# A change to a kernel

A Trainium2 kernel in raw Bass. Each change is traced through the code before it is run; then its result is given, and at the end why.

## The inputs

From the reference program:

~~~python
kernel_name = 'mk_recurrent_d4_jaxref_r8_d2b47d'
~~~

The reference program's inputs, by name, type and shape:

~~~text
L0_attn_x: float32 [4, 512, 128]
L0_attn_Wk: float32 [128, 128]
L0_attn_Wq: float32 [128, 128]
L0_attn_Wv: float32 [128, 128]
L0_attn_Wa: float32 [128, 128]
L0_attn_Wb: float32 [128, 128]
L0_ffn_Wg: float32 [128, 8]
L0_ffn_We: float32 [8, 128, 128]
L0_ffn_be: float32 [8, 128]
L1_attn_Wq: float32 [128, 1024]
L1_attn_Wk: float32 [128, 1024]
L1_attn_Wv: float32 [128, 1024]
L1_attn_Wo: float32 [1024, 128]
L1_attn_bo: float32 [128]
L1_ffn_router_W: float32 [128, 15]
L1_ffn_router_b: float32 [15]
L1_ffn_sW1: float32 [128, 128]
L1_ffn_sb1: float32 [128]
L1_ffn_sW2: float32 [128, 128]
L1_ffn_sb2: float32 [128]
L1_ffn_eW1: float32 [15, 128, 128]
L1_ffn_eb1: float32 [15, 128]
L1_ffn_eW2: float32 [15, 128, 128]
L1_ffn_eb2: float32 [15, 128]
L2_attn_Wk: float32 [128, 128]
L2_attn_Wq: float32 [128, 128]
L2_attn_Wv: float32 [128, 128]
L2_attn_Wo: float32 [128, 128]
L2_attn_bo: float32 [128]
L2_attn_kln_g: float32 [8]
L2_attn_kln_b: float32 [8]
L2_attn_qln_g: float32 [8]
L2_attn_qln_b: float32 [8]
L2_ffn_Wq: float32 [4, 128, 128]
L2_ffn_bq: float32 [4, 128]
L2_ffn_Wk: float32 [4, 128, 128]
L2_ffn_bk: float32 [4, 128]
L2_ffn_Wv: float32 [4, 128, 128]
L2_ffn_bv: float32 [4, 128]
L2_ffn_Wg1: float32 [128, 128]
L2_ffn_bg1: float32 [128]
L2_ffn_Wg2: float32 [128, 4]
L2_ffn_bg2: float32 [4]
L2_ffn_Wo: float32 [128, 128]
L2_ffn_bo: float32 [128]
L3_attn_Wq: float32 [128, 128]
L3_attn_Wk: float32 [128, 128]
L3_attn_Wv: float32 [128, 128]
L3_attn_Wo: float32 [128, 128]
L3_attn_b_o: float32 [128]
L3_attn_rel_k_emb: float32 [65, 8]
L3_attn_rel_v_emb: float32 [65, 8]
L3_ffn_up: float32 [8, 256, 128]
L3_ffn_gate: float32 [8, 256, 128]
L3_ffn_down: float32 [8, 128, 256]
L3_ffn_router: float32 [8, 128]
L3_ffn_w_up_s: float32 [256, 128]
L3_ffn_w_gate_s: float32 [256, 128]
L3_ffn_w_down_s: float32 [128, 256]
~~~

## The kernel

This version passes the check below. Parts that the changes do not touch are left out, as marked.

~~~python
import concourse.bass as bass
from concourse import mybir
from contextlib import ExitStack
import numpy as np
B, S, D = 4, 512, 128
NTT = S // 128
EPS = 1e-5
L1_HEADS, L1_DH = 16, 64
HEADS, DH = 16, 8
L1_EXPERTS = 16
L0_EXPERTS = 8
L3_EXPERTS, L3_HID = 9, 256
MAX_REL = 32
BAND = 127
WIN = 96
A_ROW = 224
GROW = 32
NPARTS = 3
STACK = NPARTS * NPARTS * DH
NEG = -1e30
class Steps:
    def __init__(self, eng, sem):
        self.eng, self.sem, self.n = eng, sem, 0
    def add(self, ins):
        ins.then_inc(self.sem, 1)
        self.n += 1
    def settle(self):
        self.eng.wait_ge(self.sem, self.n)
class Jobs:
    def __init__(self, banks, filled, emptied, jobs):
        self.banks, self.filled, self.emptied = banks, filled, emptied
        self.names = [n for n, _ in jobs]
        self.engines = [e for _, e in jobs]
    def bank(self, name):
        return self.banks[self.names.index(name) % len(self.banks)]
    def n_filled(self, name):
        return self.names.index(name) + 1
    def n_emptied(self, j):
        return self.emptied[self.engines[j]], self.engines[:j + 1].count(self.engines[j])
    def wait_free(self, pe, name):
        j = self.names.index(name) - len(self.banks)
        if j >= 0:
            pe.wait_ge(*self.n_emptied(j))
    def wait_filled(self, eng, name):
        eng.wait_ge(self.filled, self.n_filled(name))
    def wait_emptied(self, eng, name):
        eng.wait_ge(*self.n_emptied(self.names.index(name)))
    def wait_all_free(self, pe):
        for e in sorted(set(self.engines)):
            pe.wait_ge(self.emptied[e], self.engines.count(e))
def build(nc, T, out):
    f32, bf16 = mybir.dt.float32, mybir.dt.bfloat16
    ALU, ACT, AX = mybir.AluOpType, mybir.ActivationFunctionType, mybir.AxisListType
    ctx = ExitStack()
    with ctx:
        def sb(name, shape, dt=f32):
            return ctx.enter_context(nc.sbuf_tensor(name, shape, dt))
# ... lines 58 to 65 left out
        tri = sb("tri", [128, 15, 15])
        arena = sb("arena", [128, 32768], bf16)
        arena_f = arena[:, :].bitcast(f32)
        pt = sb("pt", [128, 4, NTT, S])
        pt_f = pt[:, :, :, :].rearrange("p a b c -> p (a b c)")
# ... lines 71 to 75 left out
        acc_f = acc[:, :, :].rearrange("p t d -> p (t d)")
        tmp = sb("tmp", [128, 2, NTT, D])
        ctx_raw = sb("ctx_raw", [128, S])
        ctx_n = sb("ctx_n", [128, 2, S])
        v_pad = sb("v_pad", [128, NTT, HEADS, GROW])
        negmax = sb("negmax", [128, 64])
        rowsum = sb("rowsum", [128, 64])
        ln_st = sb("ln_st", [128, NTT, 6])
        ln_mv = sb("ln_mv", [128, NTT, 2])
        ln_rs = sb("ln_rs", [128, NTT])
        minus_half = sb("minus_half", [128, 1])
        lg = sb("lg", [128, NTT, 16])
        ex = sb("ex", [128, NTT, 16])
        gate = sb("gate", [128, NTT, 16])
        rank = sb("rank", [128, NTT, 16])
        red = sb("red", [128, NTT])
        small = sb("small", [128, 64])
        def ps(name):
            return ctx.enter_context(nc.psum_tensor(name, [128, 512], f32))
        bank_s = [ps(f"bank_s{i}") for i in range(3)]
        bank_t = [ps(f"bank_t{i}") for i in range(2)]
        bank_v = ps("bank_v")
        bank_m = [ps(f"bank_m{i}") for i in range(2)]
        bank_o = bank_m[1]
        score_banks = bank_s + bank_m[0:1]
        kept = {}
        for n in ("loaded", "w0", "w1", "w2", "w3", "consts", "stored", "go0", "go1", "go2", "go3",
                  "causal_set", "v_set", "zeroed", "half_set", "v3_set"):
            kept[n] = ctx.enter_context(nc.semaphore(n))
        s_esent = [ctx.enter_context(nc.semaphore(f"s_esent{i}")) for i in range(2)]
        s_askew = [ctx.enter_context(nc.semaphore(f"s_askew{i}")) for i in range(2)]
        SENT, SKEWED = 16 * 4 * NTT // 2, 16 * HEADS // 2
        cleared = {}
        def sem(name):
            cleared[name] = ctx.enter_context(nc.semaphore(name))
            return cleared[name]
        fin, s_resumed = sem("fin"), sem("s_resumed")
        s_dve, s_act, s_pool = sem("s_dve"), sem("s_act"), sem("s_pool")
        s_var, s_rstd, s_xn = sem("s_var"), sem("s_rstd"), sem("s_xn")
        a_fill, a_act, a_dve = sem("a_fill"), sem("a_act"), sem("a_dve")
        f_fill, f_act, f_dve = sem("f_fill"), sem("f_act"), sem("f_dve")
        r_fill, r_dve = sem("r_fill"), sem("r_dve")
        r2_fill, r2_dve = sem("r2_fill"), sem("r2_dve")
        s_gate, s_lgsub, s_exp, s_acc, s_silu, s_e1 = (sem(n) for n in
                                                      ("s_gate", "s_lgsub", "s_exp", "s_acc", "s_silu", "s_e1"))
        att = {}
        for i in range(2):
            att[i] = {n: sem(f"{n}_{i}") for n in ("scored", "maxed", "exped", "turned", "ev_dve", "ev_act",
                                                   "pv", "craw", "inverted", "projected")}
        s_final = sem("s_final")
        s_round, s_rest, s_sent, s_pooled, s_mixed, s_normed, s_hvar, s_hrstd, s_again, s_taken = (sem(n) for n in (
            "s_round", "s_rest", "s_sent", "s_pooled", "s_mixed", "s_normed", "s_hvar", "s_hrstd", "s_again", "s_taken"))
        (s_qkept, s_offsets, s_tanh, s_aturned, s_amasked, s_band, s_bmasked, s_numer, s_normal, r_act) = (
            sem(n) for n in ("s_qkept", "s_offsets", "s_tanh", "s_aturned", "s_amasked", "s_band", "s_bmasked",
                             "s_numer", "s_normal", "r_act"))
# ... lines 131 to 137 left out
        def iterations(eng, go):
            return eng.Fori(0, B)
        def meet(eng, go, b):
            eng.drain().then_inc(fin, 1)
            eng.wait_ge(go, b + 1)
        def meet_sync(sp, go, b):
            meet(sp, go, b)
            sp.sem_inc(s_resumed, 1)
            sp.wait_ge(s_resumed, 1)
        def meet_and_clear(pool, go, b, others=4):
            pool.drain()
            pool.wait_ge(fin, others)
            pool.sem_clear(clear_range)
            pool.drain().then_inc(go, 1)
            pool.wait_ge(go, b + 1)
        def x_of(b):
            return x_all[:, bass.ds(b, 1), :, :].rearrange("p b t d -> p (b t) d")
        def flat(t3):
            return t3.rearrange("p t d -> p (t d)")
        def bank3(bank):
            return bank[:, :].rearrange("p (t d) -> p t d", t=NTT)
        def layer_norm(dve, b, d):
            x = x_of(b)
            for t in range(NTT):
                d.add(dve.bn_stats(ln_st[:, t, :], x[:, t, :]))
            d.settle()
            for t in range(NTT):
                dve.bn_aggr(ln_mv[:, t, :], ln_st[:, t, :]).then_inc(s_var, 1)
            dve.wait_ge(s_var, NTT)
            dve.wait_ge(s_rstd, 1)
            for t in range(NTT):
                dve.tensor_scalar(xn[:, t, :], x[:, t, :], ln_mv[:, t, 0:1], ln_rs[:, t:t + 1],
                                  ALU.subtract, ALU.mult).then_inc(s_xn, 1)
        def inverse_deviation(pool):
            pool.wait_ge(s_var, NTT)
            pool.tensor_scalar(ln_rs[:, :], ln_mv[:, :, 1], EPS, None, ALU.add).then_inc(s_pool, 1)
            pool.wait_ge(s_pool, 1)
            pool.tensor_tensor(ln_rs[:, :], ln_rs[:, :], minus_half[:, 0:1].to_broadcast([128, NTT]), ALU.pow
                               ).then_inc(s_rstd, 1)
        def turn_xn(pe, A):
            for t in range(NTT):
                pe.wait_ge(s_xn, t + 1)
                last = pe.transpose(A.bank("X")[:, t * 128:(t + 1) * 128], xn[:, t, :], ident[:, :])
            last.then_inc(A.filled, 1)
        def evac(eng, A, name, dst, src=None, scale=None):
            A.wait_filled(eng, name)
            src = A.bank(name)[:, :] if src is None else src
            if eng is nc.scalar or A.engines[A.names.index(name)] == "act":
                ins = nc.scalar.activation(dst, src, ACT.Copy, scale=1.0 if scale is None else scale)
            elif scale is None:
                ins = nc.vector.tensor_copy(dst, src)
            else:
                ins = nc.vector.tensor_scalar(dst, src, scale, None, ALU.mult)
            ins.then_inc(A.emptied[A.engines[A.names.index(name)]], 1)
        def project(pe, A, name, w, rhs, n=S):
            A.wait_free(pe, name)
            pe.matmul(A.bank(name)[:, 0:n], w, rhs, start=True, stop=True).then_inc(A.filled, 1)
        def token_products(pe, A, name, rhs, width, lhs=None, bias=None):
            A.wait_free(pe, name)
            lhs = xnT if lhs is None else lhs
            for t in range(NTT):
                o = A.bank(name)[:, t * width:(t + 1) * width]
                last = pe.matmul(o, lhs[:, t * 128:(t + 1) * 128], rhs, start=True, stop=bias is None)
                if bias is not None:
                    last = pe.matmul(o, ones_row[0:1, :], bias, start=False, stop=True)
            last.then_inc(A.filled, 1)
        def top_k(dve, d, logits, T_, E, k, mask, cmp_a, cmp_b):
# ... lines 205 to 219 left out
        def shifted(dve, d, logits, T_, E):
            d.add(dve.tensor_reduce(red[:, 0:T_], logits, AX.X, ALU.max))
            d.settle()
            dve.tensor_tensor(ex[:, 0:T_, 0:E], logits, red[:, 0:T_].unsqueeze(2).to_broadcast([128, T_, E]),
                              ALU.subtract).then_inc(s_lgsub, 1)
        def exp_logits(act, T_, E):
            act.wait_ge(s_lgsub, 1)
            act.activation(ex[:, 0:T_, 0:E], ex[:, 0:T_, 0:E], ACT.Exp).then_inc(s_exp, 1)
        def gates(dve, d, T_, E, of_all):
            d.settle()
            dve.wait_ge(s_exp, 1)
            d.add(dve.tensor_tensor(gate[:, 0:T_, 0:E], ex[:, 0:T_, 0:E], gate[:, 0:T_, 0:E], ALU.mult))
            d.settle()
            d.add(dve.tensor_reduce(red[:, 0:T_], (ex if of_all else gate)[:, 0:T_, 0:E], AX.X, ALU.add))
            d.settle()
            d.add(dve.reciprocal(red[:, 0:T_], red[:, 0:T_]))
            d.settle()
            dve.tensor_tensor(gate[:, 0:T_, 0:E], gate[:, 0:T_, 0:E],
                              red[:, 0:T_].unsqueeze(2).to_broadcast([128, T_, E]), ALU.mult).then_inc(s_gate, 1)
        def gated(dve, F, e, first=0):
            F.wait_filled(dve, f"Y{e}")
            if e - 1 - first > 0:
                dve.wait_ge(s_acc, e - 1 - first)
            dst = acc[:, :, :] if e < first else tmp[:, e % 2]
            dve.tensor_tensor(dst, bank3(F.bank(f"Y{e}")), gate[:, :, e:e + 1].to_broadcast([128, NTT, D]),
                              ALU.mult).then_inc(F.emptied["dve"], 1)
        def add_up(pool, F, es, base):
            for i, e in enumerate(es):
                F.wait_emptied(pool, f"Y{e}")
                if i:
                    pool.wait_ge(s_acc, i)
                elif base is not None:
                    F.wait_emptied(pool, base)
                pool.tensor_tensor(acc[:, :, :], acc[:, :, :], tmp[:, e % 2], ALU.add).then_inc(s_acc, 1)
        def silu_tanh(act, n):
            act.wait_ge(s_acc, n)
            act.activation(flat(tmp[:, 0]), acc_f, ACT.Tanh, scale=0.5).then_inc(s_e1, 1)
        def silu(dve, d):
            dve.wait_ge(s_e1, 1)
            dve.scalar_tensor_tensor(acc_f, flat(tmp[:, 0]), 1.0, acc_f, ALU.add, ALU.mult).then_inc(s_silu, 1)
            dve.wait_ge(s_silu, 1)
        def residual(dve, d, b, src):
            d.add(dve.scalar_tensor_tensor(tmp[:, 1], src, 0.5, acc[:, :, :], ALU.mult, ALU.mult))
            d.settle()
            x = x_of(b)
            dve.tensor_tensor(x, x, tmp[:, 1], ALU.add).then_inc(s_final, 1)
        class Attention:
            LAG = 3
            def __init__(self, which, per_group, R, scores, pv, wo, blocks=lambda k: NTT, heads=HEADS):
                self.s = att[which]
                self.heads, self.per_group, self.R = heads, per_group, R
                self.scores, self.pv_products, self.wo, self.blocks = scores, pv, wo, blocks
                self.nt = heads * NTT
                self.groups = heads // per_group
                self.per = per_group * NTT
                self.steps = self.nt + 10
            def wait_copied(self, eng, k):
                eng.wait_ge(self.s["ev_dve" if k % 2 == 0 else "ev_act"], k // 2 + 1)
            def at(self, tau, after):
                g, r = divmod(tau - after - self.LAG - (self.per - 1), self.per)
                return g if r == 0 and 0 <= g < self.groups else None
            def copy_tile(self, eng, k):
                h, i = divmod(k, NTT)
                n = self.blocks(k)
                eng.wait_ge(self.s["turned"], k + 1)
                if h >= 4:
                    eng.wait_ge(self.s["pv"], (h - 4) // self.per_group + 1)
                dst = pt[:, h % 4, 0:n, i * 128:(i + 1) * 128]
                src = bank_t[k % 2][:, 0:n * 128].rearrange("p (j i) -> p j i", j=n)
                if k % 2 == 0:
                    nc.vector.tensor_copy(dst, src).then_inc(self.s["ev_dve"], 1)
                else:
                    nc.scalar.activation(dst, src, ACT.Copy).then_inc(self.s["ev_act"], 1)
            def spread_sums(self, pe, g, bank):
                rows = 128 // self.per_group
                for i in range(NTT):
                    for m in range(self.per_group):
                        k = (self.per_group * g + m) * NTT + i
                        last = pe.matmul(bank[rows * m:rows * m + rows, i * 128:(i + 1) * 128],
                                         rowsum[:, k:k + 1].to_broadcast([128, rows]), ident[:, :],
                                         start=True, stop=True, skip_group_check=True)
                return last
# ... lines 302 to 337 left out
            def act(self, act):
                s = self.s
                for tau in range(self.steps):
# ... lines 341 to 352 left out
                    if g is not None:
                        act.wait_ge(s["pv"], g + 1)
                        if g >= 1:
                            self.R.wait_emptied(act, f"R{g - 1}")
                        act.activation(ctx_raw[:, :], bank_v[:, :], ACT.Copy).then_inc(s["craw"], 1)
            def dve(self, dve):
                s = self.s
                for tau in range(self.steps):
                    if tau < self.nt:
                        dve.wait_ge(s["scored"], tau + 1)
                        n = self.blocks(tau) * 128
                        dve.tensor_reduce(negmax[:, tau:tau + 1], score_banks[tau % 4][:, 0:n], AX.X, ALU.max,
                                          negate=True).then_inc(s["maxed"], 1)
                    k = tau - self.LAG
                    if 0 <= k < self.nt and k % 2 == 0:
# ... lines 368 to 405 left out
        def loads_sync(sp):
            sp.dma_start(x_all[:, :, :, :].rearrange("p b t d -> p (b t) d"),
                         T["x"].rearrange("b (t p) d -> p (b t) d", p=128)).then_inc(kept["loaded"], 16)
            for n in ("ident", "causal", "tri", "ones_row"):
                dst = {"ident": ident, "causal": causal_f, "tri": tri, "ones_row": ones_row}[n]
                sp.dma_start(dst[tuple(slice(None) for _ in dst.shape)], T[n]).then_inc(kept["consts"], 16)
            for key, spec in (("w0", spec0), ("w1", spec1), ("w2", spec2)):
                for n, _ in spec:
                    sp.dma_start(w[n], T[n]).then_inc(kept[key], 16)
        def wait_weights(eng, key, n):
            eng.wait_ge(kept[key], 16 * n)
# ... lines 417 to 419 left out
        L0F = lambda: Jobs(bank_s + bank_t, f_fill, {"act": f_act, "dve": f_dve},
                           [("B", "dve")] + [(f"Y{e}", "dve") for e in range(L0_EXPERTS)])
        q0, k0, ak0, v0 = (arena_f[:, i * S:(i + 1) * S] for i in range(4))
        u0 = arena_f[:, 4 * S:5 * S].rearrange("p (j d) -> p j d", j=NTT)
        gT = ctx_raw
        def l0_scores(pe, k, bank):
            return pe.matmul(bank[:, :], q0[:, k * 128:(k + 1) * 128], ak0, start=True, stop=True)
        def l0_attention():
            return Attention(0, 1, None, l0_scores, None, None, heads=1)
        def layer0_tensor(pe):
            wait_weights(pe, "consts", 4)
            wait_weights(pe, "w0", len(spec0))
            with iterations(pe, 0) as b:
                A, F, M = L0A(), L0F(), l0_attention()
# ... lines 434 to 478 left out
        def layer0_scalar(act):
            wait_weights(act, "consts", 4)
            with iterations(act, 0) as b:
                A, F, M = L0A(), L0F(), l0_attention()
# ... lines 483 to 500 left out
        def layer0_vector(dve):
            wait_weights(dve, "loaded", 1)
            wait_weights(dve, "consts", 4)
            dve.tensor_copy(ident_b[:, :], ident[:, :])
            dve.tensor_copy(causal_b[:, :], causal_f[:, :]).then_inc(kept["causal_set"], 1)
            with iterations(dve, 0) as b:
                A, F, M = L0A(), L0F(), l0_attention()
                d = Steps(dve, s_dve)
                layer_norm(dve, b, d)
                E = L0_EXPERTS
# ... lines 511 to 523 left out
                for tau in range(NTT + 2):
                    if tau < NTT:
                        dve.wait_ge(s["scored"], tau + 1)
                        dve.tensor_reduce(negmax[:, tau:tau + 1], bank_s[tau % 3][:, :], AX.X, ALU.max,
                                          negate=True).then_inc(s["maxed"], 1)
                    if tau >= 2 and tau % 2 == 0:
                        M.copy_tile(dve, tau - 2)
                silu(dve, d)
                dve.wait_ge(s["pv"], 1)
                dve.wait_ge(s["exped"], NTT)
                d.add(dve.reciprocal(rowsum[:, 0:NTT], rowsum[:, 0:NTT]))
                d.settle()
                d.add(dve.tensor_tensor(tmp[:, 0], bank3(bank_v),
                                        rowsum[:, 0:NTT].unsqueeze(2).to_broadcast([128, NTT, D]), ALU.mult))
                d.settle()
                residual(dve, d, b, tmp[:, 0])
                meet(dve, kept["go0"], b)
        def layer0_gpsimd(pool):
            pool.memset(minus_half[:, :], -0.5).then_inc(kept["half_set"], 1)
            pool.wait_ge(kept["half_set"], 1)
            with iterations(pool, 0) as b:
                F = L0F()
                inverse_deviation(pool)
                add_up(pool, F, range(L0_EXPERTS), "B")
                meet_and_clear(pool, kept["go0"], b, others=3)
        QK1 = [f"{m}{c}" for c in range(8) for m in "QK"]
        L1A = lambda: Jobs(bank_m, a_fill, {"act": a_act, "dve": a_dve},
                           [("X", "act"), ("LG", "dve")]
                           + [(n, "act" if n[0] == "Q" else "dve") for n in QK1]
                           + [(f"V{t}{i}", "dve" if i else "act") for t in range(NTT) for i in range(2)]
                           + [("GT", "dve")])
        L1F = lambda: Jobs(bank_s + bank_t, f_fill, {"act": f_act, "dve": f_dve},
                           [("B", "dve"), ("H0", "act")]
                           + [j for e in range(L1_EXPERTS)
                              for j in ([(f"H{e + 1}", "act")] if e + 1 < L1_EXPERTS else []) + [(f"Y{e}", "dve")]])
        L1R = lambda: Jobs([bank_v], r_fill, {"dve": r_dve}, [(f"R{g}", "dve") for g in range(8)])
        q1 = arena_f[:, 0:8 * S].rearrange("p (c s) -> p c s", c=8)
        k1 = arena_f[:, 8 * S:16 * S].rearrange("p (c s) -> p c s", c=8)
        v1 = arena_f[:, 16 * S:24 * S].rearrange("p (t n) -> p t n", t=NTT)
        hid = pt[:, 0]
        def l1_scores(pe, k, bank):
            h, i = divmod(k, NTT)
            p = 64 * (h % 2)
            return pe.matmul(bank[:, :], q1[p:p + 64, h // 2, i * 128:(i + 1) * 128], k1[p:p + 64, h // 2, :],
                             start=True, stop=True)
        def l1_pv(pe, g):
            for j in range(NTT):
                for m in range(2):
                    h = 2 * g + m
                    last = pe.matmul(bank_v[64 * m:64 * m + 64, :], v1[:, j, h * 64:(h + 1) * 64], pt[:, h % 4, j, :],
                                     start=(j == 0), stop=(j == NTT - 1), skip_group_check=True)
            return last
        def l1_attention():
            return Attention(0, 2, L1R(), l1_scores, l1_pv, w["w1_o"])
        def layer1_tensor(pe):
            wait_weights(pe, "w1", len(spec1))
            with iterations(pe, 1) as b:
                A, F, M = L1A(), L1F(), l1_attention()
                turn_xn(pe, A)
                A.wait_emptied(pe, "X")
                token_products(pe, A, "LG", w["w1_r"], 15, bias=w["w1_rb"])
                for n in QK1:
                    c = int(n[1:])
                    project(pe, A, n, w["w1_qkv"][:, "QK".index(n[0]), c * 128:(c + 1) * 128], xnT[:, :])
                for t in range(NTT):
                    for i in range(2):
                        A.wait_free(pe, f"V{t}{i}")
                        pe.matmul(A.bank(f"V{t}{i}")[:, :], xnT[:, t * 128:(t + 1) * 128],
                                  w["w1_qkv"][:, 2, i * 512:(i + 1) * 512], start=True, stop=True
                                  ).then_inc(A.filled, 1)
                pe.wait_ge(s_gate, 1)
                A.wait_free(pe, "GT")
                for t in range(NTT):
                    last = pe.transpose(A.bank("GT")[0:16, t * 128:(t + 1) * 128], gate[:, t, :], ident[:, :])
                last.then_inc(A.filled, 1)
                A.wait_emptied(pe, "GT")
                token_products(pe, F, "B", w["w1_eb2"], D, lhs=gT[0:16])
                project(pe, F, "H0", w["w1_e1"][:, 0, :], xnT[:, :])
                for e in range(L1_EXPERTS):
                    if e + 1 < L1_EXPERTS:
                        project(pe, F, f"H{e + 1}", w["w1_e1"][:, e + 1, :], xnT[:, :])
                    F.wait_emptied(pe, f"H{e}")
                    token_products(pe, F, f"Y{e}", w["w1_e2"][:, e, :], D, lhs=hid[:, e % 4, :])
                F.wait_all_free(pe)
                A.wait_all_free(pe)
                M.pe(pe)
                for t in range(NTT):
                    last = pe.matmul(bank_o[:, t * 128:(t + 1) * 128], ones_row[0:1, :], w["w1_bo"],
                                     start=False, stop=True, skip_group_check=True)
                last.then_inc(M.s["projected"], 1)
                meet(pe, kept["go1"], b)
        def layer1_scalar(act):
            wait_weights(act, "w1", len(spec1))
            with iterations(act, 1) as b:
                A, F, M = L1A(), L1F(), l1_attention()
                evac(act, A, "X", xnT[:, :])
                for n in QK1:
                    if n[0] == "Q":
                        evac(act, A, n, q1[:, int(n[1:]), :], scale=L1_DH ** -0.5)
                    if n == "Q1":
                        exp_logits(act, NTT, 15)
                for t in range(NTT):
                    evac(act, A, f"V{t}0", v1[:, t, 0:512])
                for e in range(L1_EXPERTS):
                    if e >= 4:
                        F.wait_filled(act, f"Y{e - 4}")
                    F.wait_filled(act, f"H{e}")
                    act.activation(hid[:, e % 4, :], F.bank(f"H{e}")[:, :], ACT.Relu, bias=w["w1_eb1"][:, e:e + 1]
                                   ).then_inc(F.emptied["act"], 1)
                silu_tanh(act, L1_EXPERTS)
                M.act(act)
                meet(act, kept["go1"], b)
        def layer1_vector(dve):
            with iterations(dve, 1) as b:
                A, F, M = L1A(), L1F(), l1_attention()
                d = Steps(dve, s_dve)
                layer_norm(dve, b, d)
                E = 15
                evac(dve, A, "LG", lg[:, :, 0:E], A.bank("LG")[:, 0:NTT * E].rearrange("p (t e) -> p t e", t=NTT))
                evac(dve, A, "K0", k1[:, 0, :])
                A.wait_emptied(dve, "LG")
                shifted(dve, d, lg[:, :, 0:E], NTT, E)
                for c in range(1, 8):
                    evac(dve, A, f"K{c}", k1[:, c, :])
                for t in range(NTT):
                    evac(dve, A, f"V{t}1", v1[:, t, 512:1024])
                n = NTT * E * E
                vp = v_pad[:, :, :, :].rearrange("p a b c -> p (a b c)")
                top_k(dve, d, lg[:, :, 0:E], NTT, E, 3, gate[:, :, 0:E], vp[:, 0:n], vp[:, n:2 * n])
                d.add(dve.memset(gate[:, :, 15:16], 1.0))
                gates(dve, d, NTT, E, of_all=True)
                evac(dve, A, "GT", gT[0:16, :], A.bank("GT")[0:16, :])
                evac(dve, F, "B", acc[:, :, :], bank3(F.bank("B")))
                for e in range(L1_EXPERTS):
                    gated(dve, F, e)
                silu(dve, d)
                M.dve(dve)
                dve.wait_ge(M.s["projected"], M.groups + 1)
                residual(dve, d, b, bank3(bank_o))
                meet(dve, kept["go1"], b)
        def layer1_gpsimd(pool):
            with iterations(pool, 1) as b:
                inverse_deviation(pool)
                add_up(pool, L1F(), range(L1_EXPERTS), "B")
                meet_and_clear(pool, kept["go1"], b, others=3)
        scratch = nc.dram_tensor("qk_parts", (4, NPARTS, 2, 128, S), bf16).ap()
        def stack(slot):
            return arena[0:STACK, slot * HEADS * S:(slot + 1) * HEADS * S].rearrange("p (h s) -> p h s", h=HEADS)
        def send_parts(sp, version, parts, ready, n, stored):
            sp.wait_ge(ready, n)
            sp.dma_start(scratch[version].rearrange("a q p s -> p (a q) s"), parts).then_inc(stored, 16)
        def fetch_stack(sp, version, which, slot, is_query, done):
            for s_ in range(NPARTS * NPARTS):
                part = s_ // NPARTS if is_query else s_ % NPARTS
                sp.dma_start(stack(slot)[s_ * DH:(s_ + 1) * DH],
                             scratch[version, part, which].rearrange("(h d) s -> d h s", d=DH)).then_inc(done, 16)
        N_FETCH = 16 * NPARTS * NPARTS
        class Split:
            def __init__(self, number, whole, parts):
                self.n, self.whole, self.parts = number, whole, parts
            def act(self, act):
                for i in range(2):
                    if i:
                        act.wait_ge(s_rest, 2 * self.n + 1)
                    act.activation(self.parts[:, i], self.whole, ACT.Copy).then_inc(s_round, 1)
            def dve(self, dve):
                for i in range(2):
                    dve.wait_ge(s_round, 2 * self.n + i + 1)
                    if i:
                        dve.wait_ge(s_rest, 2 * self.n + 1)
                    dst = self.parts[:, 2] if i else self.whole
                    dve.tensor_tensor(dst, self.whole, self.parts[:, i], ALU.subtract).then_inc(s_rest, 1)
        def part_view(words):
            return words.bitcast(bf16).rearrange("p (a n) -> p a n", a=NPARTS)
        L2A = lambda: Jobs(bank_m, a_fill, {"act": a_act, "dve": a_dve},
                           [("X", "act"), ("P1", "dve"), ("QK0", "dve"), ("QK1", "act"), ("P2", "dve"), ("VA", "act"),
                            ("WT", "dve"), ("FQ", "dve"), ("FK", "dve"), ("FV", "act"), ("QT", "act"), ("KT", "act")])
# ... lines 701 to 711 left out
        def stacked_scores(first_slot, causal):
            def scores(pe, k, bank):
                h, i = divmod(k, NTT)
                n = (i + 1) * 128 if causal else S
                last = pe.matmul(bank[:, 0:n], stack(first_slot)[:, h, i * 128:(i + 1) * 128],
                                 stack(first_slot + 1)[:, h, 0:n], start=True, stop=not causal)
                if causal:
                    last = pe.matmul(bank[:, i * 128:n], ident_b[:, :], causal_b[:, :], start=False, stop=True)
                return last
            return scores
        def group_pv(causal):
            def pv(pe, g):
                for j in range(NTT):
                    c = j * 128 if causal else 0
                    for m in range(4):
                        last = pe.matmul(bank_v[GROW * m:GROW * (m + 1), c:S], v_pad[:, j, 4 * g + m, :],
                                         pt[:, m, j, c:S], start=(j == 0), stop=(j == NTT - 1),
                                         skip_group_check=True)
                return last
            return pv
        def l2_attention(i):
            return Attention(i, 4, L2R(i), stacked_scores(2 * i, i == 1), group_pv(i == 1),
                             w["w2_fo"] if i == 0 else w["w2_o"],
                             blocks=(lambda k: k % NTT + 1) if i == 1 else (lambda k: NTT))
        def layer2_tensor(pe):
            wait_weights(pe, "w2", len(spec2))
            pe.wait_ge(kept["v_set"], 2)
            pe.wait_ge(kept["causal_set"], 1)
            with iterations(pe, 2) as b:
                A = L2A()
# ... lines 742 to 744 left out
                for i in range(2):
                    A.wait_free(pe, f"QK{i}")
                    for t in range(2):
                        last = pe.matmul(A.bank(f"QK{i}")[:, t * 256:(t + 1) * 256],
                                         xnT[:, (2 * i + t) * 128:(2 * i + t + 1) * 128], w["w2_qk"],
                                         start=True, stop=True)
                    last.then_inc(A.filled, 1)
                A.wait_emptied(pe, "P1")
# ... lines 753 to 762 left out
                for t in range(NTT):
                    o = A.bank("FV")[:, t * 128:(t + 1) * 128]
                    pe.matmul(o, xnT[:, t * 128:(t + 1) * 128], mixed_w[:, 256:384], start=True, stop=False)
                    last = pe.matmul(o, gT[0:4, 0:128], w["w2_fbv"], start=False, stop=True)
                last.then_inc(A.filled, 1)
                pe.wait_ge(s_normed, 1)
# ... lines 769 to 782 left out
        def layer2_scalar(act):
            wait_weights(act, "w2", len(spec2))
            with iterations(act, 2) as b:
                A = L2A()
# ... lines 787 to 792 left out
                Split(0, whole2[0], parts2[0]).act(act)
                act.wait_ge(kept["v_set"], 2)
                act_copy = A.bank("FV")[:, :].rearrange("p (t h d) -> p t h d", t=NTT, h=HEADS)
                A.wait_filled(act, "FV")
                act.activation(v_pad[:, :, :, 0:DH], act_copy, ACT.Copy).then_inc(A.emptied["act"], 1)
                evac(act, A, "QT", whole2[1][:, 0:S])
                evac(act, A, "KT", whole2[1][:, S:2 * S])
                A.wait_emptied(act, "KT")
                Split(1, whole2[1], parts2[1]).act(act)
                for i in range(2):
# ... lines 803 to 805 left out
                    if i == 0:
                        act.wait_ge(s_taken, 1)
                        act.activation(flat(tmp[:, 0]), acc_f, ACT.Tanh, scale=0.5).then_inc(s_e1, 1)
                meet(act, kept["go2"], b)
        def layer2_vector(dve):
            wait_weights(dve, "w2", len(spec2))
            scale2 = float(D) ** -0.25
            dve.tensor_scalar(ln_scaled, w["w2_ln"], scale2, None, ALU.mult).then_inc(kept["causal_set"], 1)
            dve.wait_ge(kept["causal_set"], 2)
            with iterations(dve, 2) as b:
                A = L2A()
# ... lines 817 to 860 left out
                sq = heads_sq.rearrange("p (n d) -> p n d", d=DH)
                n = NTT * 2 * HEADS
                wide = [128, n, DH]
                d.add(dve.tensor_reduce(h_sum, v, AX.X, ALU.add))
# ... lines 865 to 872 left out
                d.settle()
                dve.tensor_scalar(h_var, h_var, 1.0 / DH, EPS, ALU.mult, ALU.add).then_inc(s_hvar, 1)
                dve.wait_ge(s_hrstd, 1)
                d.add(dve.tensor_tensor(v, v, h_var.unsqueeze(2).to_broadcast(wide), ALU.mult))
                d.settle()
                v5 = heads_qk.rearrange("p (t a h d) -> p t a h d", t=NTT, a=2, h=HEADS)
                for what, op in ((0, ALU.mult), (2, ALU.add)):
                    for a in range(2):
                        par = ln_scaled[:, what + a, :].unsqueeze(1).unsqueeze(1).to_broadcast([128, NTT, HEADS, DH])
                        ins = dve.tensor_tensor(v5[:, :, a], v5[:, :, a], par, op)
                        if what == 2 and a == 1:
                            ins.then_inc(s_normed, 1)
                        else:
                            d.add(ins)
                    if what == 0:
                        d.settle()
                Split(1, whole2[1], parts2[1]).dve(dve)
                dve.wait_ge(s_sent, 32)
                l2_attention(0).dve(dve)
                dve.wait_ge(att[0]["projected"], 4)
                dve.tensor_copy(acc[:, :, :], bank3(bank_o)).then_inc(s_taken, 1)
                silu(dve, d)
                l2_attention(1).dve(dve)
                dve.wait_ge(att[1]["projected"], 4)
                residual(dve, d, b, bank3(bank_o))
                meet(dve, kept["go2"], b)
        def layer2_gpsimd(pool):
            pool.memset(v_pad[:, :, :, :].rearrange("p a b c -> p (a b c)"), 0.0).then_inc(kept["v_set"], 1)
            pool.wait_ge(kept["v_set"], 1)
            pool.memset(v_pad[:, :, :, DH:DH + 1].rearrange("p a b c -> p (a b) c"), 1.0).then_inc(kept["v_set"], 1)
            with iterations(pool, 2) as b:
                inverse_deviation(pool)
                pool.wait_ge(s_hvar, 1)
                pool.tensor_tensor(h_var, h_var, minus_half[:, 0:1].to_broadcast([128, 128]), ALU.pow
                                   ).then_inc(s_hrstd, 1)
                pool.wait_ge(att[0]["pv"], 4)
                L2A().wait_emptied(pool, "VA")
                pool.tensor_copy(v_pad[:, :, :, 0:DH], va[:, :, :].rearrange("p t (h d) -> p t h d", h=HEADS)
                                 ).then_inc(s_again, 1)
                meet_and_clear(pool, kept["go2"], b)
        def load_weights(sp, spec, views, sem_):
            for n, _ in spec:
                sp.dma_start(views[n], T[n]).then_inc(sem_, 16)
        def layer2_sync(sp):
            sp.wait_ge(kept["go1"], B)
            load_weights(sp, [(n, None) for n in W3B], {n: late_views[n] for n in W3B}, kept["w3"])
            with iterations(sp, 2) as b:
                for i in range(2):
                    send_parts(sp, i, parts2[i].rearrange("p a (q s) -> p (a q) s", q=2), s_rest, 2 * i + 2, s_sent)
                    sp.wait_ge(s_sent, 16 * (i + 1))
                    fetch_stack(sp, i, 0, 2 * i, True, s_stacked[i])
                    fetch_stack(sp, i, 1, 2 * i + 1, False, s_stacked[i])
                meet_sync(sp, kept["go2"], b)
        E_ROW = HEADS * BAND
        A_SLOT = 32 + 128 * A_ROW
        offset_scores = nc.dram_tensor("offset_scores", (S, HEADS, BAND), f32)
        skewed = nc.dram_tensor("skewed_probs", (2, NTT, A_SLOT), f32)
        spec3b = [(n, T[n].shape) for n in W3B]
        spec3a = [("w3_rk", T["w3_rk"].shape)]
        w3b = carve(wb, spec3b + [("masked0", (128, S)), ("masked1", (128, S))])
        w3a = carve(wa, spec3a + [("banded", (128, 2, NTT, 128)), ("bandedT", (BAND, 4, S))])
        N_W3 = len(spec3a) + len(spec3b)
        L3E = 4 * NTT
        L3A = lambda: Jobs(bank_m, a_fill, {"act": a_act, "dve": a_dve},
                           [("X", "act"), ("LG", "dve"), ("Q", "act"), ("K", "dve"), ("V", "act")]
                           + [(f"E{j}", "act" if j % 2 else "dve") for j in range(L3E)])
        L3F = lambda: Jobs(bank_s + bank_t, f_fill, {"act": f_act, "dve": f_dve},
                           [(f"{m}{e}{i}", "dve") for e in range(1) for i in range(2) for m in "GU"]
                           + [(n, "dve") for e in range(1, L3_EXPERTS)
                              for n in [f"{m}{e}{i}" for i in range(2) for m in "GU"] + [f"Y{e - 1}"]]
                           + [(f"Y{L3_EXPERTS - 1}", "dve")])
        L3R = lambda: Jobs([bank_v], r_fill, {"act": r_act}, [(f"R{g}", "act") for g in range(4)])
        hid3 = pt_f[:, 0:2048].rearrange("p (a i s) -> p a i s", a=2, i=2)
        tanh3 = pt_f[:, 2048:3072].rearrange("p (a s) -> p a s", a=2)
# ... lines 947 to 955 left out
        def window(i, c):
            w0 = i * 128 + 32 * c - 32
            return max(0, w0), min(S, w0 + WIN), max(0, w0) - w0
        class OffsetAttention(Attention):
            def __init__(self, b):
                self.b = b
                super().__init__(0, 4, L3R(), None, None, w3b["w3_o"])
                self.steps = self.nt + 18
            def pe(self, pe):
                s = self.s
                for tau in range(self.steps):
                    if tau < self.nt:
# ... lines 968 to 973 left out
                        for c in range(4):
                            lo, hi, at = window(i, c)
                            rows, at_q = slice(32 * c, 32 * c + 32), i * 128 + 32 * c
                            for slot, a, z in ((2, 0, lo), (3, hi, S), (1, lo, hi)):
                                if z > a:
                                    pe.matmul(bank[rows, a:z], stack(0)[:, h, at_q:at_q + 32],
                                              stack(slot)[:, h, a:z], start=True, stop=(slot != 1),
                                              skip_group_check=True)
                            last = pe.matmul(bank[rows, lo:hi], ident[:, rows], near[:, h % 2, i, at:at + hi - lo],
                                             start=False, stop=True, skip_group_check=True)
                        last.then_inc(s["scored"], 1)
                    k = tau - self.LAG
# ... lines 986 to 994 left out
                    if g is not None:
# ... lines 996 to 999 left out
                        for j in range(NTT):
                            for m in range(4):
                                last = pe.matmul(bank_v[GROW * m:GROW * (m + 1), :], v_pad[:, j, 4 * g + m, :],
                                                 pt[:, m, j, :], start=(j == 0), stop=False, skip_group_check=True)
                        last.then_inc(s["pv"], 1)
                    h, r = divmod(tau - 11, NTT)
                    if r == 0 and 0 <= h < HEADS:
                        pe.wait_ge(s_askew[h % 2], self.b * SKEWED + 16 * (h // 2 + 1))
                        if h >= 1:
# ... lines 1009 to 1014 left out
                    if g is not None:
                        pe.wait_ge(s_amasked, 4 * (g + 1))
                        for m in range(4):
                            last = pe.matmul(bank_v[GROW * m:GROW * (m + 1), :], w3b["w3_rvb"],
                                             w3a["bandedT"][:, m, :], start=False, stop=True, skip_group_check=True)
                        last.then_inc(s_band, 1)
                    g = self.at(tau, 9)
# ... lines 1022 to 1026 left out
                    if g is not None:
                        self.R.wait_emptied(pe, f"R{g}")
                        pe.matmul(bank_v[:, :], w3b["w3_sel"], ctx_raw[:, :], start=True, stop=False)
                        for n in range(2):
                            pe.wait_ge(s_bmasked, 2 * g + n + 1)
# ... lines 1032 to 1035 left out
                    if g is not None:
                        pe.wait_ge(s_normal, g + 1)
                        for t in range(NTT):
                            last = pe.matmul(bank_o[:, t * 128:(t + 1) * 128], ctx_n[:, g % 2, t * 128:(t + 1) * 128],
                                             self.wo[:, g, :], start=(g == 0 and t == 0), stop=(g == self.groups - 1),
                                             skip_group_check=True)
                        last.then_inc(s["projected"], 1)
            def act(self, act):
                s = self.s
                for tau in range(self.steps):
# ... lines 1046 to 1057 left out
                    if g is not None:
                        act.wait_ge(s_band, g + 1)
                        if g >= 1:
                            act.wait_ge(s_numer, g)
                        act.activation(ctx_raw[:, :], bank_v[:, :], ACT.Copy).then_inc(s["craw"], 1)
                    g = self.at(tau, 10)
                    if g is not None:
                        if g >= 1:
                            act.wait_ge(s_normal, g)
                        self.R.wait_filled(act, f"R{g}")
                        act.activation(sums_sb, self.R.bank(f"R{g}")[:, :], ACT.Copy).then_inc(r_act, 1)
            def dve(self, dve):
                s = self.s
                for tau in range(self.steps):
                    if tau < self.nt:
                        dve.wait_ge(s["scored"], tau + 1)
                        dve.tensor_reduce(negmax[:, tau:tau + 1], offset_banks[tau % 3][:, :], AX.X, ALU.max,
                                          negate=True).then_inc(s["maxed"], 1)
                    k = tau - self.LAG
                    if 0 <= k < self.nt and k % 2 == 0:
# ... lines 1078 to 1121 left out
                def load_near(h):
                    for c in range(4):
                        src = bass.AP(offset_scores, 32 * c * E_ROW + h * BAND + 31,
                                      [[E_ROW - 1, 32], [128 * E_ROW, NTT], [1, WIN]])
                        sp.dma_start(near[32 * c:32 * c + 32, h % 2], src).then_inc(s_near[h % 2], 16)
# ... lines 1127 to 1140 left out
        def layer3_tensor(pe):
            wait_weights(pe, "w3", N_W3)
            pe.wait_ge(kept["v3_set"], 17)
            with iterations(pe, 3) as b:
                A, F = L3A(), L3F()
# ... lines 1146 to 1156 left out
                def down(e):
                    F.wait_free(pe, f"Y{e}")
                    F.wait_emptied(pe, f"U{e}1")
                    for t in range(NTT):
                        for i in range(2):
                            last = pe.matmul(F.bank(f"Y{e}")[:, t * 128:(t + 1) * 128],
                                             hid3[:, e % 2, i, t * 128:(t + 1) * 128], w3b["w3_down"][:, e, i * D:(i + 1) * D],
                                             start=(i == 0), stop=(i == 1))
                    last.then_inc(F.filled, 1)
# ... lines 1166 to 1178 left out
        def layer3_scalar(act):
            wait_weights(act, "w3", N_W3)
            act.wait_ge(kept["v3_set"], 17)
            with iterations(act, 3) as b:
                A, F = L3A(), L3F()
                evac(act, A, "X", xnT[:, :])
                A.wait_filled(act, "Q")
                act.activation(q_kept, A.bank("Q")[:, :], ACT.Copy, scale=DH ** -0.5).then_inc(s_qkept, 1)
                evac(act, A, "Q", whole3[0][:, 0:S], scale=DH ** -0.5)
                A.wait_filled(act, "V")
                act.activation(v_pad[:, :, :, 0:DH], A.bank("V")[:, :].rearrange("p (t h d) -> p t h d", t=NTT, h=HEADS),
                               ACT.Copy).then_inc(a_act, 1)
                A.wait_emptied(act, "Q")
                A.wait_emptied(act, "K")
# ... lines 1193 to 1199 left out
                for n in range(2 * L3_EXPERTS):
                    name = f"G{n // 2}{n % 2}"
                    F.wait_filled(act, name)
                    if n >= 2:
                        F.wait_emptied(act, f"G{(n - 2) // 2}{n % 2}")
                    act.activation(tanh3[:, n % 2], F.bank(name)[:, :], ACT.Tanh, scale=0.5).then_inc(s_tanh, 1)
                silu_tanh(act, L3_EXPERTS - 1)
                act.wait_ge(s_sent, 32)
                OffsetAttention(b).act(act)
                meet(act, kept["go3"], b)
        def layer3_vector(dve):
            wait_weights(dve, "w3", N_W3)
            with iterations(dve, 3) as b:
                A, F, M = L3A(), L3F(), OffsetAttention(b)
# ... lines 1214 to 1255 left out
        def layer3_gpsimd(pool):
            flat_v = v_pad[:, :, :, :].rearrange("p a b c -> p (a b c)")
            pool.memset(flat_v, 0.0).then_inc(kept["v3_set"], 1)
            pool.wait_ge(kept["v3_set"], 1)
            zeros = 2 * NTT * A_SLOT // 128
            pool.dma_start(bass.AP(skewed, 0, [[zeros, 128], [1, zeros]]), flat_v[:, 0:zeros]
                           ).then_inc(kept["zeroed"], 16)
            pool.wait_ge(kept["zeroed"], 16)
            for j in range(NTT):
                for a in range(4):
                    u = DH + 4 * j + a
                    pool.memset(v_pad[32 * a:32 * a + 32, j, :, u:u + 1], 1.0).then_inc(kept["v3_set"], 1)
            pool.wait_ge(kept["v3_set"], 17)
            with iterations(pool, 3) as b:
                A, F = L3A(), L3F()
# ... lines 1271 to 1282 left out
        def layer3_sync(sp):
            load_weights(sp, spec3a, w3a, kept["w3"])
            sp.wait_ge(kept["zeroed"], 16)
            with iterations(sp, 3) as b:
                for i in range(2):
# ... lines 1288 to 1295 left out
        def output_sync(sp):
            sp.dma_start(out.rearrange("b (t p) d -> p (b t) d", p=128),
                         x_all[:, :, :, :].rearrange("p b t d -> p (b t) d")).then_inc(kept["stored"], 16)
            sp.wait_ge(kept["stored"], 16)
        @block.sync
        def _(sp):
            loads_sync(sp)
            layer2_sync(sp)
            layer3_sync(sp)
            output_sync(sp)
        @block.tensor
        def _(pe):
            layer0_tensor(pe)
            layer1_tensor(pe)
            layer2_tensor(pe)
            layer3_tensor(pe)
        @block.vector
        def _(dve):
            layer0_vector(dve)
            layer1_vector(dve)
            layer2_vector(dve)
            layer3_vector(dve)
        @block.scalar
        def _(act):
            layer0_scalar(act)
            layer1_scalar(act)
            layer2_scalar(act)
            layer3_scalar(act)
        @block.gpsimd
        def _(pool):
            layer0_gpsimd(pool)
            layer1_gpsimd(pool)
            layer2_gpsimd(pool)
            layer3_gpsimd(pool)
def laid_out(i):
# ... lines 1331 to 1333 left out
    T = {"x": a["L0_attn_x"]}
# ... lines 1335 to 1351 left out
    def padded_out(wo, bo):
        p = np.zeros((4, GROW, 4, 128), f)
        p[:, 0:DH] = wo.reshape(4, 4, DH, 128).transpose(1, 2, 0, 3)
        p[0, DH, 0] = bo
        return p.reshape(128, 4, 128)
# ... lines 1357 to 1373 left out
        both = np.concatenate([a["L3_ffn_" + n], a[f"L3_ffn_w_{n}_s"][None]])
# ... lines 1375 to 1378 left out
    T["w3_relk"] = c(np.stack([np.tile(rk[0], HEADS), np.tile(rk[2 * MAX_REL], HEADS)], 1))
# ... lines 1380 to 1406 left out
def kernel(**inputs):
    import concourse.bacc as bacc
    from concourse.bass_utils import run_bass_kernel_spmd
    arrays = laid_out(inputs)
    nc = bacc.Bacc("TRN2", target_bir_lowering=False, num_devices=1)
    T = {n: nc.dram_tensor(f"in_{n}", v.shape, mybir.dt.from_np(v.dtype), kind="ExternalInput").ap()
         for n, v in arrays.items()}
    out = nc.dram_tensor("out_x", (B, S, D), mybir.dt.float32, kind="ExternalOutput").ap()
    build(nc, T, out)
    r = run_bass_kernel_spmd(nc, [{f"in_{n}": v for n, v in arrays.items()}], core_ids=[0])
    return r.results[0]["out_x"]
~~~

## The check

Each version is built for the chip and then run in the instruction-level simulator with its race detector on. The run must end, and the outputs must be finite and agree with the reference within bounds. A version can fail by a data race, a semaphore race, a deadlock, NaN or inf, wrong values, a read of memory that it has not written, or a refusal by the build. The simulator fills memory that was never written with NaN and refuses most reads of bytes that still belong to an earlier tile.

## Change 1, to the kernel above

~~~diff
--- before.py
+++ after.py
@@ -100,7 +100,7 @@
         score_banks = bank_s + bank_m[0:1]
         kept = {}
         for n in ("loaded", "w0", "w1", "w2", "w3", "consts", "stored", "go0", "go1", "go2", "go3",
-                  "causal_set", "v_set", "zeroed", "half_set", "v3_set"):
+                  "causal_set", "q1_zeroed", "stack_zeroed", "v_set", "zeroed", "half_set", "v3_set"):
             kept[n] = ctx.enter_context(nc.semaphore(n))
         s_esent = [ctx.enter_context(nc.semaphore(f"s_esent{i}")) for i in range(2)]
         s_askew = [ctx.enter_context(nc.semaphore(f"s_askew{i}")) for i in range(2)]
@@ -557,15 +557,13 @@
                            + [j for e in range(L1_EXPERTS)
                               for j in ([(f"H{e + 1}", "act")] if e + 1 < L1_EXPERTS else []) + [(f"Y{e}", "dve")]])
         L1R = lambda: Jobs([bank_v], r_fill, {"dve": r_dve}, [(f"R{g}", "dve") for g in range(8)])
-        q1 = arena_f[:, 0:8 * S].rearrange("p (c s) -> p c s", c=8)
-        k1 = arena_f[:, 8 * S:16 * S].rearrange("p (c s) -> p c s", c=8)
-        v1 = arena_f[:, 16 * S:24 * S].rearrange("p (t n) -> p t n", t=NTT)
+        q1 = arena_f[:, 0:16 * S].rearrange("p (h s) -> p h s", h=L1_HEADS)
+        k1 = arena_f[:, 16 * S:24 * S].rearrange("p (c s) -> p c s", c=8)
+        v1 = arena_f[:, 24 * S:32 * S].rearrange("p (t n) -> p t n", t=NTT)
         hid = pt[:, 0]
         def l1_scores(pe, k, bank):
             h, i = divmod(k, NTT)
-            p = 64 * (h % 2)
-            return pe.matmul(bank[:, :], q1[p:p + 64, h // 2, i * 128:(i + 1) * 128], k1[p:p + 64, h // 2, :],
-                             start=True, stop=True)
+            return pe.matmul(bank[:, :], q1[:, h, i * 128:(i + 1) * 128], k1[:, h // 2, :], start=True, stop=True)
         def l1_pv(pe, g):
             for j in range(NTT):
                 for m in range(2):
@@ -617,9 +615,15 @@
             with iterations(act, 1) as b:
                 A, F, M = L1A(), L1F(), l1_attention()
                 evac(act, A, "X", xnT[:, :])
+                act.wait_ge(kept["q1_zeroed"], 1)
                 for n in QK1:
                     if n[0] == "Q":
-                        evac(act, A, n, q1[:, int(n[1:]), :], scale=L1_DH ** -0.5)
+                        A.wait_filled(act, n)
+                        for m in range(2):
+                            rows = slice(64 * m, 64 * m + 64)
+                            last = act.activation(q1[rows, 2 * int(n[1:]) + m, :], A.bank(n)[rows, :], ACT.Copy,
+                                                  scale=L1_DH ** -0.5)
+                        last.then_inc(a_act, 1)
                     if n == "Q1":
                         exp_logits(act, NTT, 15)
                 for t in range(NTT):
@@ -662,13 +666,14 @@
                 residual(dve, d, b, bank3(bank_o))
                 meet(dve, kept["go1"], b)
         def layer1_gpsimd(pool):
+            pool.memset(arena_f[:, 0:16 * S], 0.0).then_inc(kept["q1_zeroed"], 1)
             with iterations(pool, 1) as b:
                 inverse_deviation(pool)
                 add_up(pool, L1F(), range(L1_EXPERTS), "B")
                 meet_and_clear(pool, kept["go1"], b, others=3)
         scratch = nc.dram_tensor("qk_parts", (4, NPARTS, 2, 128, S), bf16).ap()
         def stack(slot):
-            return arena[0:STACK, slot * HEADS * S:(slot + 1) * HEADS * S].rearrange("p (h s) -> p h s", h=HEADS)
+            return arena[:, slot * HEADS * S:(slot + 1) * HEADS * S].rearrange("p (h s) -> p h s", h=HEADS)
         def send_parts(sp, version, parts, ready, n, stored):
             sp.wait_ge(ready, n)
             sp.dma_start(scratch[version].rearrange("a q p s -> p (a q) s"), parts).then_inc(stored, 16)
@@ -897,6 +902,9 @@
                 residual(dve, d, b, bank3(bank_o))
                 meet(dve, kept["go2"], b)
         def layer2_gpsimd(pool):
+            for p in (64, 96):
+                pool.memset(arena[p:p + 32, :], 0.0).then_inc(kept["stack_zeroed"], 1)
+            pool.wait_ge(kept["stack_zeroed"], 2)
             pool.memset(v_pad[:, :, :, :].rearrange("p a b c -> p (a b c)"), 0.0).then_inc(kept["v_set"], 1)
             pool.wait_ge(kept["v_set"], 1)
             pool.memset(v_pad[:, :, :, DH:DH + 1].rearrange("p a b c -> p (a b) c"), 1.0).then_inc(kept["v_set"], 1)
@@ -916,6 +924,7 @@
         def layer2_sync(sp):
             sp.wait_ge(kept["go1"], B)
             load_weights(sp, [(n, None) for n in W3B], {n: late_views[n] for n in W3B}, kept["w3"])
+            sp.wait_ge(kept["stack_zeroed"], 2)
             with iterations(sp, 2) as b:
                 for i in range(2):
                     send_parts(sp, i, parts2[i].rearrange("p a (q s) -> p (a q) s", q=2), s_rest, 2 * i + 2, s_sent)
~~~

### Trace

1. The hunks in order.
 - Hunk 1 adds two semaphores to `kept`: `q1_zeroed` and `stack_zeroed`.
 - Hunk 2 moves layer 1's operands in `arena_f`: `q1` becomes 16 heads in [0, 16S), `k1` goes to [16S, 24S), `v1` to [24S, 32S). `l1_scores` contracts over all 128 partitions.
 - Hunk 3 makes ScalarE wait on `q1_zeroed` and replaces each Q evacuation by two 64-row activations with one increment of `a_act`.
 - Hunk 4 adds a GpSimd memset of `arena_f[:, 0:16 * S]` before layer 1's loop, and makes `stack(slot)` span 128 partitions instead of 72.
 - Hunk 5 adds two memsets of arena partitions 64–95 and 96–127 before layer 2's loop, with `wait_ge(kept["stack_zeroed"], 2)`.
 - Hunk 6 makes the sync queue wait for `stack_zeroed` ≥ 2 before its layer 2 loop.

2. Semaphores. Both new names are in `kept`, allocated before the `cleared` group begins at `fin`. `clear_range` is in left-out lines. The names in `cleared` follow one another, and neither new name falls between them. Each new semaphore has only one incrementing engine. `q1_zeroed` reaches 1 once; ScalarE's wait for 1 repeats in four iterations and stays true. `stack_zeroed` goes 1, 2 and is never lowered by a printed line. Two more names, on a list of roughly a hundred at most, stay inside the 256 of a core.

3. Bounds. `arena` is 32768 bf16 per partition, so 16384 fp32 = 32·512. `q1` ends at 8192, `k1` at 12288, `v1` at 16384: exact, no growth. `k1` is 8·512 and `v1` is 4·1024, as their rearranges need; `q1` is 16·512.

4. Does [24S, 32S), unused by layer 1 before, hold something live? Layer 0's printed views stop at 5S. Layer 2's four stack slots are 16·512 = 8192 bf16 each, so they cover all 32768 elements, which rules out layer 2 weights loaded early by `loads_sync`. Where `w` is carved for layer 1 is left out; the printed late carves use `wa` and `wb`, not `arena`. No printed line puts another tensor in that tail.

5. Layer 1 numerics. Chunk c of Q holds heads 2c in rows 0–63 and 2c+1 in rows 64–127. The old form read `q1[p:p+64, h // 2]` with `p = 64 * (h % 2)`. The new one writes `q1[rows, 2 * c + m]` from `A.bank(n)[rows, :]`. For h = 0: c = 0, m = 0, rows 0–63 data, 64–127 zero. For h = 7: c = 3, m = 1, rows 64–127 data of chunk 3. For h = 15: c = 7, m = 1. `k1[:, h // 2, :]` holds both heads of the pair; the zero half of `q1` cancels the wrong one with finite K values. The sum equals the old 64-row product.

6. Do the zero halves survive four iterations? In layer 1 the printed writers of the arena are the two Q activations (data halves only), K evacuations (16S on) and V evacuations (24S on). Layer 0 runs its four iterations before. The zeros stay.

7. Is the layer 1 memset ordered after layer 0's last arena reads? GpSimd reaches it after `meet_and_clear(pool, kept["go0"], b, others=3)`, which does `pool.wait_ge(fin, others)` after the drains of TensorE, ScalarE and VectorE. Those are the engines using layer 0's views; closed. On the other side, ScalarE has `act.wait_ge(kept["q1_zeroed"], 1)` before its first Q write. TensorE reads `q1` only after `A.wait_all_free(pe)`, hence after all `a_act` increments, of which the Q ones are issued after that wait. VectorE's K and V writes lie outside the memset's bytes.

8. The Q pair has an increment on the second activation only. Could the first still be running when `a_act` rises? The Trainium skill's PSUM page states that ScalarE's queue is strict FIFO and that an engine-attached update fires on completion of its instruction. With in-order execution the increment on the second covers the first. The two touch disjoint rows, so neither depends on the other. Counts: `[("X","act")]` is 1, then one per Q0..Q7, matching eight `last.then_inc(a_act, 1)`. Q7's `n_emptied` is 9; V's four evacuations bring 13. The wait for a free bank therefore sees the same totals as before.

9. Operand legality. The activations start at partitions 0 and 64 with 64 rows, PSUM input and SBUF fp32 output at identical rows. GpSimd's memsets are SBUF only; starts 64 and 96 with 32 rows each are quadrant-aligned. The score matmul takes 128×128 stationary and 128×512 moving into a single 2 KiB bank.

10. Deadlock. The `q1_zeroed` memset needs nothing from layer 1. ScalarE already needed GpSimd's `s_rstd` through `xn` for the X evacuation. No cycle arises. In layer 2, sync first waits for `go1` ≥ 4, set by GpSimd, then for memsets GpSimd issues right after; no return edge.

11. Layer 2's memsets against layer 1's reads. TensorE's `q1`, `k1`, `v1` reads precede its `meet(pe, kept["go1"], b)`; GpSimd waits for three `fin` and passes `go1`. Ordered. Against the fetches: partitions 64–71 are written by `fetch_stack` with s_ = 8, rows 64–71. Those DMAs follow `sp.wait_ge(kept["stack_zeroed"], 2)`, so the zeros cannot land over data.

12. What do rows 72–127 contain at TensorE's reads? Both memsets take `arena[p:p + 32, :]`, all four slots. GpSimd waits for both, then increments `v_set`; TensorE's `pe.wait_ge(kept["v_set"], 2)` orders its reads after the zeros. Stationary and moving rows 72–127 are zero, so layer 2's sums equal the 72-row ones; layer 1's leftovers are gone.

13. Could a later writer dirty these rows, for layer 2's next batch or for layer 3? `fetch_stack` writes 9·8 = 72 rows only. Where `whole2`, `parts2`, `heads_sq`, `whole3`, `parts3` and `near` lie is left out. `dve.wait_ge(s_sent, 32)` before `l2_attention(0).dve(dve)` fits parts living in `pt`, which attention overwrites; layer 3's `hid3` and `tanh3` take `pt_f[0:3072]`, leaving 5120 words. This is consistent with the arena holding stacks alone, though it does not prove the hidden definitions.

14. Layer 3's matmuls pair `stack(0)[:, h, at_q:at_q + 32]` with `stack(slot)[:, h, a:z]`: both now have 128 rows, so the contraction matches. The output column tile is still `rows`, and the identity matmul that closes each window's group (slot 1) already had 128 rows, so the accumulation flags act on the same bank and quadrant.

15. The riskiest access is the widened stack read of rows 72–127, closed by `pool.wait_ge(kept["stack_zeroed"], 2)` ahead of `v_set` and by the 72-row fetch. The remaining doubt is a hidden view in the arena's upper rows or layer 1 tail. No printed line gives a failure, so the forecast is a pass.

Verdict before the run: it passes the check (chance of passing: 87 in 100).

### Result

The version passed the check.

## Why change 1 passed

A near version failed with a data race:

~~~text
RaceCondition: Serialization hazard (Pool instruction with Q7 core 0 writing SBUF partitions 64-79 then Pool instruction with Q7 core 4 writing SBUF partitions 64-79): the earlier instruction is Pool instruction #123 and engine Pool is only synchronized with Pool instructions through #122 when the current instruction issues; two Q7 cores both reading, or both writing, the same 16 SBUF partitions at the same time can corrupt data and hang the Pool engine (seen on trn2 hardware). Make the Pool engine wait for the earlier instruction's completion before it issues the current one.
Earlier instruction:
[cut]
~~~

From that version to this one:

~~~diff
--- before.py
+++ after.py
@@ -905,4 +905,5 @@
             for p in (64, 96):
                 pool.memset(arena[p:p + 32, :], 0.0).then_inc(kept["stack_zeroed"], 1)
+            pool.wait_ge(kept["stack_zeroed"], 2)
             pool.memset(v_pad[:, :, :, :].rearrange("p a b c -> p (a b c)"), 0.0).then_inc(kept["v_set"], 1)
             pool.wait_ge(kept["v_set"], 1)
~~~

The easiest place to break is the row clearing that the 128-row `stack` needs. `pool.memset(arena[p:p + 32, :], 0.0)` runs at start 64 and start 96, and the next Pool instruction is a memset of all 128 partitions of `v_pad`.

For Pool compute instructions the Q7 cores are counted from the operand's start partition (settled fact). At start 64, core 0 writes 64–79; in the `v_pad` memset, which starts at 0, core 4 writes 64–79. The near version's message names exactly those two cores and partitions, so its pair is the `p = 64` memset (#123) and the `v_pad` memset.

The tensors differ, so this is no overlap of bytes. The message gives the rule: two cores writing the same 16 SBUF partitions at once can corrupt data and hang the Pool engine. The Trainium skill adds that consecutive Pool instructions are no barrier between cores.

`pool.wait_ge(kept["stack_zeroed"], 2)`, the only line that differs, holds the `v_pad` memset until both arena memsets complete. The two need no wait between them: starts 64 and 96 put cores 0 and 1 on 64–95, then on 96–127. The same wait also puts the zeros before `v_set`, on which TensorE waits. The simulator's pass is not a chip run.

The trace in hindsight. The forecast was right. Step 12 decided it: it quotes that GpSimd "waits for both, then increments `v_set`", and step 15 names the same line. Both credit it only with zeroing rows 72–127 before TensorE reads. The core clash with the `v_pad` memset was not seen; step 9 checked starts 64 and 96 for quadrants alone.

The recounts hold: 32·512 = 16384 words; 1 + 8 + 4 = 13 `a_act` increments; 8192 − 3072 = 5120.

Steps 4 and 13 leaned on left-out views, and step 2 on the unseen `clear_range`. The pass settles for this run that no hidden view in the arena broke the result.

To carry over. When a Pool instruction with a nonzero start partition is added, map its cores from that start and check its Pool neighbours for another core on the same 16 partitions, both reading or both writing, even in a different tensor; if there is one, look for a wait on the earlier instruction's completion or an explicit drain.
